# A change to a kernel

A Trainium2 kernel in Tile for eight cores. Each change is traced through the code before it is run; then its result is given, and at the end why.

## The inputs

From the reference program:

~~~python
kernel_name = 'mk_cond_seq_d1_seqx_r4_d685b3'
~~~

The reference program's inputs, by name, type and shape, before any split over the cores:

~~~text
x: bfloat16 [8, 256, 288]
cond_1152: bfloat16 [8, 288]
L0_cond_w_mod: bfloat16 [288, 1728]
L0_cond_b_mod: bfloat16 [1728]
L0_cond_w_qkv: bfloat16 [288, 864]
L0_cond_b_qkv: bfloat16 [864]
L0_cond_g_q: bfloat16 [18]
L0_cond_g_k: bfloat16 [18]
L0_cond_w_proj: bfloat16 [288, 288]
L0_cond_b_proj: bfloat16 [288]
L0_cond_w1: bfloat16 [288, 1152]
L0_cond_b1: bfloat16 [1152]
L0_cond_w2: bfloat16 [1152, 288]
L0_cond_b2: bfloat16 [288]
~~~

## The kernel

This version passes the check below. Lines that stand in the diff are not repeated here, as marked.

~~~python
import math
from concourse import bass, mybir
from concourse.libnrt import PhysicalAddress, get_fabric, logical_to_physical_core_id
F32 = mybir.dt.float32
BF16 = mybir.dt.bfloat16
I32 = mybir.dt.int32
ALU = mybir.AluOpType
ACTF = mybir.ActivationFunctionType
AX = mybir.AxisListType
ET = mybir.EngineType
N_CORES = 8
H = 288
NH = 16
HD = 18
MLP = 1152
KC = 96
NM = MLP // 128
EPS = 1e-6
SAFE_BOUND = 64.0
WA = 2 * H + 32
def input_shard_spec():
    cores = ("core_a", "core_b", "hbm")
    return {"x": (cores, None, None), "cond_1152": (cores, None)}
def bc(ap, dim, n):
    ap = ap.unsqueeze(dim)
    shape = list(ap.shape)
    shape[dim] = n
    return ap.broadcast_to(shape)
def row(ap):
    return ap.rearrange("(o n) -> o n", o=1)
def kp(k):
    return KC + 1 if k == 2 else KC
def kernel(tc, ins, outs):
    nc = tc.nc
    with (
        tc.sbuf_pool(name="sb", bufs=1) as sb,
        tc.sbuf_pool(name="prob", bufs=3) as prob,
        tc.psum_pool(name="ps", bufs=1) as ps,
    ):
        body(tc, nc, ins, outs[0], sb, prob, ps)
def body(tc, nc, ins, out, sb, prob, ps):
    x = ins["x"]
    c = ins["cond_1152"]
    w_mod, b_mod = ins["L0_cond_w_mod"], ins["L0_cond_b_mod"]
    w_qkv, b_qkv = ins["L0_cond_w_qkv"], ins["L0_cond_b_qkv"]
    g_q, g_k = ins["L0_cond_g_q"], ins["L0_cond_g_k"]
    w_proj, b_proj = ins["L0_cond_w_proj"], ins["L0_cond_b_proj"]
    w1, b1 = ins["L0_cond_w1"], ins["L0_cond_b1"]
    w2, b2 = ins["L0_cond_w2"], ins["L0_cond_b2"]
# ... lines 50 to 57 stand in the diff
    gqk = S([1, 2, HD], BF16, "gqk")
    wm = S([KC + 1, 3, 6 * H], BF16, "wm")
    wq = S([KC + 1, 3, 3 * H], BF16, "wq")
    wp = S([73, 4, H], BF16, "wp")
    w1s = S([KC + 1, 3, MLP], BF16, "w1s")
    w2s = S([128, NM, H], BF16, "w2s")
    b2b = S([128, H], BF16, "b2b")
    w_mod_v = w_mod.rearrange("(k p) n -> p k n", p=KC)
# ... lines 66 to 88 stand in the diff
    oT = [S([128, 4, 128], BF16, f"oT{t}") for t in range(2)]
    sT = S([KC + 1, 3], BF16, "sT")
# ... lines 91 to 106 stand in the diff
            fill=0.0, base=0, channel_multiplier=1,
# ... lines 108 to 124 stand in the diff
        rs = S([128, 2], F32, "rs")
        nmr = S([128, 2], F32, "nmr")
        xc = [S([128, H], BF16, f"xc{t}") for t in range(2)]
        for t in range(2):
            dve.bn_stats(out=st[:, t, :], in_=xs[:, t, :])
        for t in range(2):
            dve.bn_aggr(out=mv[:, t, :], in_=st[:, t, :])
# ... lines 132 to 145 stand in the diff
        pool.tensor_scalar(out=nega[:], in0=cT[:], scalar1=-1.0, scalar2=80.0, op0=ALU.mult, op1=ALU.min)
        pool.tensor_tensor(out=ex[:], in0=ebase[:], in1=nega[:], op=ALU.pow)
# ... lines 148 to 173 stand in the diff
                for k in range(3):
                    pe.matmul(
# ... lines 176 to 367 stand in the diff
                    start=False, stop=(k == 3), skip_group_check=True,
                )
        st2 = [S([128, 6], F32, f"st2{t}") for t in range(2)]
# ... lines 371 to 483 stand in the diff
    with tc.collective(replica_groups=[list(range(N_CORES))], shared_outs=[every[:]], sems=2) as cc:
        for arm in tc.SwitchCoreId([ET.Pool, ET.SP]):
            rank = arm.logical % 8
            def peer(r):
                phys = logical_to_physical_core_id(arm.logical - rank + r, arm.node_id_4)
                return PhysicalAddress.from_phys(phys, node_id=arm.node_id_4)
            def mask(a, b):
                return get_fabric().get_dma_mask(a.rid, int(a.se_id), b.rid, int(b.se_id))
            if rank == 0:
                n_eng = sum(bin(mask(peer(r), arm.pa)).count("1") for r in range(1, N_CORES))
                cc.wait_entry_barrier(synchronizes=[every[:]])
                for t in range(2):
                    nc.sync.dma_start(out=out_v[:, t, 0, :], in_=ob[t][:])
                    cc.wait_inc(cc.sems[t], n_eng, acquire=[every[:, t, 1:, :]])
                    nc.sync.dma_start(out=out_v[:, t, 1:, :], in_=every[:, t, 1:, :])
            else:
                dst = peer(0)
                for t in range(2):
                    cc.remote_dma(
                        every[:, t, rank, :], ob[t][:], remote_sem=cc.sems[t],
                        pid=dst.pnc, routing_id=dst.rid, dma_engine_mask=mask(arm.pa, dst),
                    )
~~~

## The check

Each version is built for the chip and then run in the instruction-level simulator with its race detector on. The run must end, and the outputs must be finite and agree with the reference within bounds. A version can fail by a data race, a semaphore race, a deadlock, NaN or inf, wrong values, a read of memory that it has not written, or a refusal by the build. The simulator fills memory that was never written with NaN and refuses most reads of bytes that still belong to an earlier tile. Tile gives a tile its slot at its first write; tiles of one tag take their slots in the order in which the code first writes them, while other ready work may be reordered; a deadlock over slots is found when the kernel is built.

## Change 1, to the kernel above

~~~diff
--- before.py
+++ after.py
@@ -50,8 +50,8 @@
     pe, dve, act, pool = nc.tensor, nc.vector, nc.scalar, nc.gpsimd
     def S(shape, dt, name):
         return sb.tile(shape, dt, name=name)
-    def P(tag, name, shape, dt=F32):
-        return ps.tile(list(shape), dt, name=name, tag=tag, bufs={"S": 2, "o": 1, "m": 1, "x": 2}[tag])
+    def P(bank, name, shape, dt=F32):
+        return ps.tile(list(shape), dt, name=name, offset=2048 * bank)
     tok = [slice(0, 128), slice(128, 256)]
     xs = S([128, 2, H], BF16, "xs")
     cT = S([KC, 3], BF16, "cT")
@@ -66,23 +66,29 @@
     w_qkv_v = w_qkv.rearrange("(k p) n -> p k n", p=KC)
     nc.sync.dma_start(out=xs[:], in_=x.rearrange("o (t p) h -> p (o t) h", p=128))
     nc.sync.dma_start(out=wq[0:KC, :, 0 : 2 * H], in_=w_qkv_v[:, :, 0 : 2 * H])
-    nc.sync.dma_start(out=wm[0:KC, :, 0:WA], in_=w_mod_v[:, :, 0:WA])
+    nc.sync.dma_start(out=wm[KC : KC + 1, 2, :], in_=row(b_mod))
+    nc.sync.dma_start(out=wq[KC : KC + 1, 2, :], in_=row(b_qkv))
+    nc.sync.dma_start(out=gqk[:, 0, :], in_=row(g_q))
+    nc.sync.dma_start(out=gqk[:, 1, :], in_=row(g_k))
     nc.sync.dma_start(out=wq[0:KC, :, 2 * H :], in_=w_qkv_v[:, :, 2 * H :])
     nc.sync.dma_start(out=wm[0:KC, :, WA:], in_=w_mod_v[:, :, WA:])
-    nc.sync.dma_start(out=wp[0:72], in_=w_proj.rearrange("(k p) n -> p k n", p=72))
+    wp_v = w_proj.rearrange("(a b c m) n -> b m a c n", a=2, b=2, c=2)
+    for i in range(2):
+        nc.sync.dma_start(
+            out=wp[36 * i : 36 * i + 36].rearrange("p (a c) n -> p a c n", a=2), in_=wp_v[i]
+        )
     nc.sync.dma_start(out=w1s[0:KC], in_=w1.rearrange("(k p) n -> p k n", p=KC))
     nc.sync.dma_start(out=w2s[:], in_=w2.rearrange("(m p) n -> p m n", p=128))
     nc.sync.dma_start(out=wp[72:73, 3, :], in_=row(b_proj))
     nc.sync.dma_start(out=w1s[KC : KC + 1, 2, :], in_=row(b1))
     nc.sync.dma_start(out=b2b[:], in_=row(b2).broadcast_to([128, H]))
-    warm = S([128, 512], BF16, "warm")
     eps = S([128, 1], F32, "eps")
     ident = S([128, 128], BF16, "ident")
     nhalf = S([128, NH], F32, "nhalf")
     mean128 = S([128, 128], BF16, "mean128")
     one1 = S([1, 1], F32, "one1")
     ebase = S([KC, 3], F32, "ebase")
-    qk = S([128, 2, 2, NH, 32], BF16, "qk")
+    qk = S([128, 2, 2, 2, 8, 32], BF16, "qk")
     va = S([128, 2, NH, HD + 1], BF16, "va")
     xnT = [S([KC + 1, 3, 128], BF16, f"xnT{t}") for t in range(2)]
     xmT = [S([KC + 1, 3, 128], BF16, f"xmT{t}") for t in range(2)]
@@ -91,16 +97,20 @@
     sB = S([KC + 1, 3, 128], BF16, "sB")
     grow = S([1, 4, 32], F32, "grow")
     every = S([128, 2, N_CORES, H], BF16, "every")
+    tiny = S([128, 1], F32, "tiny")
     with tc.manual_schedule(engines={ET.PE, ET.DVE, ET.Activation, ET.Pool}):
         with nc.allow_non_contiguous_dma(reason="288 elements"):
             act.dma_start(out=cT[:], in_=c.rearrange("o (k p) -> p (o k)", p=KC))
-        act.dma_start(out=wm[KC : KC + 1, 2, :], in_=row(b_mod))
-        act.dma_start(out=wq[KC : KC + 1, 2, :], in_=row(b_qkv))
-        pool.dma_start(out=gqk[:, 0, :], in_=row(g_q))
-        pool.dma_start(out=gqk[:, 1, :], in_=row(g_k))
-        dve.memset(warm[:], 1.0 / 128.0)
+        act.dma_start(out=wm[0:KC, :, 0:WA], in_=w_mod_v[:, :, 0:WA])
+        dve.memset(mean128[:], 1.0 / 128.0)
         dve.memset(eps[:], EPS)
         dve.memset(one1[:], 1.0)
+        act.activation(out=tiny[:], in_=eps[:], func=ACTF.Sqrt)
+        dve.memset(wq[KC : KC + 1, 0:2, 0 : 2 * H], 0.0)
+        for t in range(2):
+            dve.memset(xnT[t][KC : KC + 1, 2, :], 1.0)
+        dve.memset(grow[:], 0.0)
+        dve.memset(grow[:, :, 0:1], 1.0)
         pool.memset(ident[:], 1.0)
         pool.affine_select(
             out=ident[:], in_=ident[:], pattern=[[-1, 128]], compare_op=ALU.is_equal,
@@ -108,17 +118,18 @@
         )
         pool.memset(ebase[:], math.e)
         pool.memset(sT[:], 1.0)
-        pool.memset(wq[KC : KC + 1, 0:2, 0 : 2 * H], 0.0)
         pool.memset(nhalf[:], -0.5)
-        dve.memset(mean128[:], 1.0 / 128.0)
-        for t in range(2):
-            dve.memset(xnT[t][KC : KC + 1, 2, :], 1.0)
-        dve.memset(qk[:].rearrange("p a b c d -> p (a b c d)"), 0.0)
-        dummy = P("x", "dummy", [128, 512])
-        def keep_busy(n, dst=None):
+        pool.memset(qk[:].rearrange("p a b c d e -> p (a b c d e)"), 0.0)
+        for half in range(2):
+            pool.memset(qk[:, half, 1].rearrange("p t h d -> p (t h) d")[:, :, 0:1], 1.0)
+        def keep_busy(n, dst, cols=512):
             for _ in range(n):
-                pe.matmul((dst or dummy)[:, 0:512], lhsT=mean128[:], rhs=warm[:], start=True, stop=True, skip_group_check=True)
-        keep_busy(10)
+                pe.matmul(
+                    dst[:, 0:cols], lhsT=mean128[:], rhs=bc(mean128[:], 1, 4)[:, 0 : cols // 128, :],
+                    start=True, stop=True, skip_group_check=True,
+                )
+        busy = P(5, "busy", [128, 512])
+        keep_busy(9, busy)
         st = S([128, 2, 6], F32, "st")
         mv = S([128, 2, 2], F32, "mv")
         sd = S([128, 2], F32, "sd")
@@ -132,14 +143,10 @@
         act.activation(out=sd[:], in_=mv[:, :, 1], func=ACTF.Sqrt, bias=eps[:])
         dve.reciprocal(rs[:], sd[:])
         dve.scalar_tensor_tensor(out=nmr[:], in0=mv[:, :, 0], scalar=-1.0, in1=rs[:], op0=ALU.mult, op1=ALU.mult)
+        act.activation(out=xc[1][:], in_=xs[:, 1, :], func=ACTF.Identity, bias=nmr[:, 1:2], scale=rs[:, 1:2])
         dve.tensor_scalar(
             out=xc[0][:], in0=xs[:, 0, :], scalar1=mv[:, 0, 0:1], scalar2=rs[:, 0:1], op0=ALU.subtract, op1=ALU.mult
         )
-        act.activation(out=xc[1][:], in_=xs[:, 1, :], func=ACTF.Identity, bias=nmr[:, 1:2], scale=rs[:, 1:2])
-        xT_ps = [P("o", "xT0", [KC, 3, 128], BF16), P("m", "xT1", [KC, 3, 128], BF16)]
-        for t in range(2):
-            for k in range(3):
-                pe.transpose(xT_ps[t][:, k, :], xc[t][:, k * KC : (k + 1) * KC], ident[:])
         nega = S([KC, 3], F32, "nega")
         ex = S([KC, 3], F32, "ex")
         sg = S([KC, 3], F32, "sg")
@@ -148,26 +155,42 @@
         dve.tensor_scalar(out=ex[:], in0=ex[:], scalar1=1.0, scalar2=None, op0=ALU.add)
         dve.reciprocal(sg[:], ex[:])
         dve.tensor_tensor(out=sT[0:KC], in0=sg[:], in1=cT[:], op=ALU.mult)
-        pool.tensor_copy(sB[0:KC], bc(sT[0:KC], 2, 128))
-        pool.tensor_copy(sB[KC : KC + 1], bc(sT[KC : KC + 1], 2, 128))
-        wsum = S([KC + 1, 2, 3, NH], F32, "wsum")
-        wc = S([KC + 1, 2, 3, H], BF16, "wc")
-        def centre(s, eng):
-            w4 = wq[:, :, s * H : (s + 1) * H].rearrange("p k (g d) -> p k g d", d=HD)
-            dve.tensor_reduce(out=wsum[:, s], in_=w4, axis=AX.X, op=ALU.add)
-            dve.tensor_scalar(out=wsum[:, s], in0=wsum[:, s], scalar1=1.0 / HD, scalar2=None, op0=ALU.mult)
-            for k in range(3) if eng is pool else (slice(0, 3),):
-                eng.tensor_tensor(
-                    out=wc[:, s, k].rearrange("p g -> p g" if eng is pool else "p k g -> p k g").rearrange(
-                        "p (g d) -> p g d" if eng is pool else "p k (g d) -> p k g d", d=HD),
-                    in0=w4[:, k],
-                    in1=bc(wsum[:, s, k], 2 if eng is pool else 3, HD),
-                    op=ALU.subtract,
-                )
-        centre(1, dve)
+        xT_ps = [P(2 + t, f"xT{t}", [KC, 3, 128], BF16) for t in range(2)]
+        for t in range(2):
+            for k in range(3):
+                pe.transpose(xT_ps[t][:, k, :], xc[t][:, k * KC : (k + 1) * KC], ident[:])
+        wsum = S([KC + 1, 2, 2, 3, 8], F32, "wsum")
+        wneg = S([KC + 1, 2, 2, 3, 8], BF16, "wneg")
+        def means(half, s, eng):
+            a = s * H + half * (H // 2)
+            eng.tensor_reduce(
+                out=wsum[:, half, s], in_=wq[:, :, a : a + H // 2].rearrange("p k (g d) -> p k g d", d=HD),
+                axis=AX.X, op=ALU.add,
+            )
+        tree = S([KC + 1, 3, 8, 12], F32, "tree")
+        def means_scale(half, eng):
+            eng.tensor_scalar(
+                out=wneg[:, half].rearrange("p a b c -> p (a b c)"), in0=wsum[:, half].rearrange("p a b c -> p (a b c)"),
+                scalar1=-1.0 / HD, scalar2=None, op0=ALU.mult,
+            )
+        def means_tree(half, s):
+            a = s * H + half * (H // 2)
+            w = wq[:, :, a : a + H // 2].rearrange("p k (g d) -> p k g d", d=HD)
+            pool.tensor_tensor(out=tree[:, :, :, 0:9], in0=w[:, :, :, 0:9], in1=w[:, :, :, 9:18], op=ALU.add)
+            pool.tensor_tensor(out=tree[:, :, :, 9:12], in0=tree[:, :, :, 0:3], in1=tree[:, :, :, 3:6], op=ALU.add)
+            pool.tensor_tensor(out=tree[:, :, :, 9:12], in0=tree[:, :, :, 9:12], in1=tree[:, :, :, 6:9], op=ALU.add)
+            pool.tensor_tensor(out=tree[:, :, :, 9], in0=tree[:, :, :, 9], in1=tree[:, :, :, 10], op=ALU.add)
+            pool.tensor_tensor(out=wsum[:, half, s], in0=tree[:, :, :, 9], in1=tree[:, :, :, 11], op=ALU.add)
+        for s in (1, 0):
+            means(0, s, dve)
+        means_scale(0, dve)
+        for s in (1, 0):
+            means_tree(1, s)
+        means_scale(1, pool)
+        pool.tensor_copy(sB[:], bc(sT[:], 2, 128))
         modv = S([KC, 12], F32, "modv")
-        def mod_cols(dst, j0, tag):
-            mp = P(tag, f"mod_ps{dst}", [128, 6])
+        def mod_cols(dst, j0, bank):
+            mp = P(bank, f"mod_ps{dst}", [128, 6])
             for j in range(6):
                 a = (j0 + j) * KC
                 w = min(128, 6 * H - a)
@@ -176,192 +199,198 @@
                         mp[0:w, j : j + 1], lhsT=wm[0 : kp(k), k, a : a + w], rhs=sT[0 : kp(k), k : k + 1],
                         start=(k == 0), stop=(k == 2),
                     )
+            return mp
+        def mod_evac(mp, dst):
             dve.tensor_copy(modv[:, dst : dst + 3], mp[0:KC, 0:3])
             dve.tensor_scalar(
                 out=modv[:, dst + 3 : dst + 6], in0=mp[0:KC, 3:6], scalar1=1.0, scalar2=None, op0=ALU.add
             )
-        mod_cols(0, 0, "x")
-        def modulate(dst, src_ps, o, on_act):
-            for k in range(3):
-                sc, sh = modv[:, o + 3 + k : o + 4 + k], modv[:, o + k : o + k + 1]
-                if on_act:
-                    act.activation(out=dst[0:KC, k, :], in_=src_ps[:, k, :], func=ACTF.Identity, bias=sh, scale=sc)
-                else:
-                    dve.tensor_scalar(
-                        out=dst[0:KC, k, :], in0=src_ps[:, k, :], scalar1=sc, scalar2=sh, op0=ALU.mult, op1=ALU.add
-                    )
-        modulate(xnT[0], xT_ps[0], 0, False)
-        modulate(xnT[1], xT_ps[1], 0, True)
-        centre(0, pool)
-        sq = S([128, 2, 2, H], F32, "sq")
+        keep_busy(2, busy)
+        mp = mod_cols(0, 0, 4)
+        keep_busy(4, busy)
+        gg = S([1, HD], F32, "gg")
+        gvec = S([128, 1], F32, "gvec")
+        gmax = S([1, 1], F32, "gmax")
+        unsafe = S([1, 1], I32, "unsafe")
+        dve.scalar_tensor_tensor(
+            out=gg[:], in0=gqk[:, 0, :], scalar=HD**-0.5, in1=gqk[:, 1, :], op0=ALU.mult, op1=ALU.mult
+        )
+        dve.tensor_reduce(out=gmax[:], in_=gg[:], axis=AX.X, op=ALU.max, apply_absolute_value=True)
+        dve.tensor_scalar(
+            out=unsafe[:], in0=gmax[:], scalar1=float(HD), scalar2=SAFE_BOUND, op0=ALU.mult, op1=ALU.is_gt
+        )
+        dve.tensor_copy(grow[:, :, 1 : HD + 1], bc(gg[:], 1, 4))
+        mod_evac(mp, 0)
+        def modulate(dst, src_ps, o, k, on_act):
+            sc, sh = modv[:, o + 3 + k : o + 4 + k], modv[:, o + k : o + k + 1]
+            if on_act:
+                act.activation(out=dst[0:KC, k, :], in_=src_ps[:, k, :], func=ACTF.Identity, bias=sh, scale=sc)
+            else:
+                dve.tensor_scalar(
+                    out=dst[0:KC, k, :], in0=src_ps[:, k, :], scalar1=sc, scalar2=sh, op0=ALU.mult, op1=ALU.add
+                )
+        for k in range(3):
+            modulate(xnT[0], xT_ps[0], 0, k, False)
+            modulate(xnT[1], xT_ps[1], 0, k, True)
+        gv_ps = P(4, "gv_ps", [128, 1])
+        pe.matmul(gv_ps[:], lhsT=grow[:].rearrange("p a b -> p (a b)"), rhs=one1[:], start=True, stop=True)
+        dve.tensor_copy(gvec[:], gv_ps[:])
+        HH = H // 2
+        sq = S([128, 2, 2, 2 * HH], F32, "sq")
         ss = S([128, 2, 2, NH], F32, "ss")
         sdk = S([128, 2, 2, NH], F32, "sdk")
         rqk = S([128, 2, 2, NH], F32, "rqk")
-        qr = S([128, 2, H], BF16, "qr")
-        qk_ps = [P("S", f"qk_ps{t}", [128, 2, 512]) for t in range(2)]
         def heads(ap):
             return ap.rearrange("p (h d) -> p h d", d=HD)
-        def project(t, s):
-            for k in range(3):
-                pe.matmul(
-                    qk_ps[t][:, s, 0:H], lhsT=xnT[t][0 : kp(k), k, :], rhs=wc[0 : kp(k), s, k, :],
-                    start=(k == 0), stop=(k == 2),
-                )
-        def square(t, s):
-            act.activation(out=sq[:, t, s], in_=qk_ps[t][:, s, 0:H], func=ACTF.Square)
-        def sumsq(t, s):
-            dve.tensor_reduce(out=ss[:, t, s], in_=heads(sq[:, t, s]), axis=AX.X, op=ALU.add)
-        def root(t, s):
-            act.activation(out=sdk[:, t, s], in_=ss[:, t, s], func=ACTF.Sqrt, bias=eps[:], scale=1.0 / HD)
-        def norm_k(t):
-            dve.reciprocal(rqk[:, t, 1], sdk[:, t, 1])
+        def project(half, s, pq):
+            a = s * H + half * HH
+            for t in range(2):
+                for k in range(3):
+                    pe.matmul(
+                        pq[:, t * HH : (t + 1) * HH], lhsT=xnT[t][0 : kp(k), k, :], rhs=wq[0 : kp(k), k, a : a + HH],
+                        start=(k == 0), stop=False,
+                    )
+                    pe.matmul(
+                        heads(pq[:, t * HH : (t + 1) * HH]), lhsT=xnT[t][0 : kp(k), k, :],
+                        rhs=bc(wneg[0 : kp(k), half, s, k], 2, HD), start=False, stop=(k == 2),
+                    )
+        def sumsq(eng, half, s):
+            eng.tensor_reduce(out=ss[:, half, s], in_=heads(sq[:, half, s]), axis=AX.X, op=ALU.add)
+        def normed(half, s, pq):
             dve.tensor_tensor(
-                out=qk[:, t, 1, :, 1 : HD + 1], in0=heads(qk_ps[t][:, 1, 0:H]), in1=bc(rqk[:, t, 1], 2, HD), op=ALU.mult
-            )
-        def norm_q(t):
-            pool.tensor_tensor(
-                out=qk[:, t, 0, :, 1 : HD + 1], in0=heads(qr[:, t]), in1=bc(rqk[:, t, 0], 2, HD), op=ALU.mult
-            )
-        project(0, 1)
-        project(1, 1)
-        project(0, 0)
-        project(1, 0)
-        square(0, 1)
-        sumsq(0, 1)
-        square(1, 1)
-        sumsq(1, 1)
-        root(0, 1)
-        norm_k(0)
-        square(0, 0)
-        sumsq(0, 0)
-        root(1, 1)
-        norm_k(1)
-        act.activation(out=qr[:, 0], in_=qk_ps[0][:, 0, 0:H], func=ACTF.Copy)
-        root(0, 0)
-        dve.reciprocal(rqk[:, 0, 0], sdk[:, 0, 0])
-        norm_q(0)
-        square(1, 0)
-        sumsq(1, 0)
-        act.activation(out=qr[:, 1], in_=qk_ps[1][:, 0, 0:H], func=ACTF.Copy)
-        pool.tensor_scalar(out=sdk[:, 1, 0], in0=ss[:, 1, 0], scalar1=1.0 / HD, scalar2=EPS, op0=ALU.mult, op1=ALU.add)
-        pool.tensor_tensor(out=rqk[:, 1, 0], in0=sdk[:, 1, 0], in1=nhalf[:], op=ALU.pow)
-        norm_q(1)
+                out=qk[:, half, s].rearrange("p t h d -> p (t h) d")[:, :, 1 : HD + 1],
+                in0=heads(pq[:, 0 : 2 * HH]), in1=bc(rqk[:, half, s], 2, HD), op=ALU.mult,
+            )
+        kT = S([128, 4, 256], BF16, "kT")
+        qT = S([128, 4, 256], BF16, "qT")
+        def flip(dst, t, s, g):
+            pe.transpose(
+                dst, qk[:, g // 2, s, t, 4 * (g % 2) : 4 * (g % 2) + 4, :].rearrange("p h d -> p (h d)"), ident[:]
+            )
+        def flip_half(half, s, bank, name, ts=(0, 1)):
+            f = P(bank, name, [128, 2, 128 * len(ts)], BF16)
+            for i, t in enumerate(ts):
+                for g in range(2):
+                    flip(f[:, g, tok[i]], t, s, 2 * half + g)
+            return f
+        def evac_k(half, f):
+            dve.tensor_scalar(
+                out=kT[:, 2 * half : 2 * half + 2, :], in0=f[:], scalar1=gvec[:], scalar2=None, op0=ALU.mult
+            )
+        flag = nc.values_load(
+            unsafe[0:1, 0:1], engines=(ET.PE, ET.DVE, ET.Pool), min_val=0, max_val=1,
+            skip_runtime_bounds_check_because="is_gt writes 0 or 1",
+        )
+        with tc.If(flag > 0, preferred_fallthrough_block=False):
+            nmax = S([128, 2, 2, 8], F32, "nmax")
+            for half in range(2):
+                for s in range(2):
+                    pq = P(0, f"f_{half}{s}", [128, 512])
+                    project(half, s, pq)
+                    dve.tensor_copy(sq[:, half, s], pq[:, 0 : 2 * HH])
+                    dve.tensor_tensor(out=sq[:, half, s], in0=sq[:, half, s], in1=sq[:, half, s], op=ALU.mult)
+                    sumsq(dve, half, s)
+                    pool.tensor_scalar(
+                        out=sdk[:, half, s], in0=ss[:, half, s], scalar1=1.0 / HD, scalar2=EPS,
+                        op0=ALU.mult, op1=ALU.add,
+                    )
+                    pool.tensor_tensor(out=rqk[:, half, s], in0=sdk[:, half, s], in1=nhalf[:], op=ALU.pow)
+                    normed(half, s, pq)
+                evac_k(half, flip_half(half, 1, 0, f"f_kT{half}"))
+                fq = flip_half(half, 0, 1, f"f_qT{half}")
+                dve.tensor_copy(qT[:, 2 * half : 2 * half + 2, :], fq[:])
+                for t in range(2):
+                    for h in range(8):
+                        g, j = 2 * half + h // 4, h % 4
+                        fp = P(6 + h % 2, f"f_s{half}{t}{h}", [128, 512])
+                        pe.matmul(
+                            fp[:, 0:256], lhsT=qT[32 * j : 32 * j + 32, g, tok[t]],
+                            rhs=kT[32 * j : 32 * j + 32, g, :], start=True, stop=True,
+                        )
+                        dve.tensor_reduce(
+                            out=nmax[:, half, t, h : h + 1], in_=fp[:, 0:256], axis=AX.X, op=ALU.max, negate=True
+                        )
+            for half in range(2):
+                dve.tensor_copy(qk[:, half, 0, :, :, 0:1], nmax[:, half].unsqueeze(3))
+        pq = {}
+        for half in range(2):
+            for s in (1, 0):
+                pq[half, s] = P([[1, 0], [7, 6]][half][s], f"pq{half}{s}", [128, 512])
+                project(half, s, pq[half, s])
+                act.activation(out=sq[:, half, s], in_=pq[half, s][:, 0 : 2 * HH], func=ACTF.Square)
+                sumsq(dve if half == 0 else dve, half, s)
+        def root(half):
+            act.activation(out=sdk[:, half], in_=ss[:, half], func=ACTF.Sqrt, bias=eps[:], scale=1.0 / HD)
         pool.memset(va[:, :, :, HD : HD + 1], 1.0)
+        root(0)
+        dve.reciprocal(rqk[:, 0], sdk[:, 0])
         for t in range(2):
-            vp = P("x", f"v_ps{t}", [128, H])
+            vp = P(2 + t, f"v_ps{t}", [128, H])
             for k in range(3):
                 pe.matmul(
                     vp[:], lhsT=xnT[t][0 : kp(k), k, :], rhs=wq[0 : kp(k), k, 2 * H : 3 * H],
                     start=(k == 0), stop=(k == 2),
                 )
             act.activation(out=va[:, t, :, 0:HD], in_=heads(vp[:]), func=ACTF.Copy)
-        gate = S([128, 2, H], BF16, "gate")
-        for i, j0 in ((0, 2), (1, 5)):
-            gp = P("m", f"gate_ps{i}", [128, H])
-            for k in range(3):
-                pe.matmul(
-                    gp[:], lhsT=sB[0 : kp(k), k, :], rhs=wm[0 : kp(k), k, j0 * H : (j0 + 1) * H],
-                    start=(k == 0), stop=(k == 2),
-                )
-            act.activation(out=gate[:, i, :], in_=gp[:], func=ACTF.Copy)
-        gg = S([1, HD], F32, "gg")
-        dve.memset(grow[:], 0.0)
-        dve.memset(grow[:, :, 0:1], 1.0)
-        dve.scalar_tensor_tensor(
-            out=gg[:], in0=gqk[:, 0, :], scalar=HD**-0.5, in1=gqk[:, 1, :], op0=ALU.mult, op1=ALU.mult
-        )
-        dve.tensor_copy(grow[:, :, 1 : HD + 1], bc(gg[:], 1, 4))
-        gv_ps = P("o", "gv_ps", [128, 1])
-        pe.matmul(gv_ps[:], lhsT=grow[:].rearrange("p a b -> p (a b)"), rhs=one1[:], start=True, stop=True)
-        gvec = S([128, 1], F32, "gvec")
-        dve.tensor_copy(gvec[:], gv_ps[:])
-        gmax = S([1, 1], F32, "gmax")
-        unsafe = S([1, 1], I32, "unsafe")
-        dve.tensor_reduce(out=gmax[:], in_=gg[:], axis=AX.X, op=ALU.max, apply_absolute_value=True)
-        dve.tensor_scalar(
-            out=unsafe[:], in0=gmax[:], scalar1=float(HD), scalar2=SAFE_BOUND, op0=ALU.mult, op1=ALU.is_gt
-        )
-        dve.memset(qk[:, :, 1, :, 0:1], 1.0)
-        qT = [S([128, 4, 128], BF16, f"qT{t}") for t in range(2)]
-        kT = S([128, 4, 256], BF16, "kT")
-        def flip(dst, t, s, g):
-            pe.transpose(dst, qk[:, t, s, 4 * g : 4 * g + 4, :].rearrange("p h d -> p (h d)"), ident[:])
-        def make_kT():
-            kT_ps = P("m", "kT_ps", [128, 4, 256], BF16)
-            for t in range(2):
-                for g in range(4):
-                    flip(kT_ps[:, g, tok[t]], t, 1, g)
-            for g in (0, 2):
-                dve.tensor_scalar(
-                    out=kT[:, g : g + 2, :], in0=kT_ps[:, g : g + 2, :], scalar1=gvec[:], scalar2=None, op0=ALU.mult
-                )
-        def make_qT(t):
-            qT_ps = P("o", f"qT_ps{t}", [128, 4, 128], BF16)
-            for g in range(4):
-                flip(qT_ps[:, g, :], t, 0, g)
-            dve.tensor_copy(qT[t][:], qT_ps[:])
-        flag = nc.values_load(unsafe[0:1, 0:1], min_val=0, max_val=1)
-        with tc.If(flag > 0):
-            nmax = S([128, 2, NH], F32, "nmax")
-            make_kT()
-            for t in range(2):
-                make_qT(t)
-                for g in range(4):
-                    for half in range(2):
-                        fp = P("S", f"f_ps{g}{t}{half}", [128, 2, 512])
-                        for i in range(2):
-                            j = 2 * half + i
-                            pe.matmul(
-                                fp[:, i, 0:256], lhsT=qT[t][32 * j : 32 * j + 32, g, :],
-                                rhs=kT[32 * j : 32 * j + 32, g, :], start=True, stop=True,
-                            )
-                        h0 = 4 * g + 2 * half
-                        dve.tensor_reduce(
-                            out=nmax[:, t, h0 : h0 + 2], in_=fp[:, :, 0:256], axis=AX.X, op=ALU.max, negate=True
-                        )
-            dve.tensor_copy(qk[:, :, 0, :, 0:1], nmax[:].unsqueeze(3))
-        x1 = [P("x", f"x1_{t}", [128, 512]) for t in range(2)]
-        on = [S([128, NH, HD], BF16, f"on{t}") for t in range(2)]
-        steps = [(t, gp, jp) for t in range(2) for gp in range(2) for jp in range(2)]
+        root(1)
+        act.activation(out=tiny[:], in_=eps[:], func=ACTF.Exp)
+        normed(0, 1, pq[0, 1])
+        normed(0, 0, pq[0, 0])
+        busy = P(5, "busy1", [128, 512])
+        keep_busy(4, busy)
+        kf = flip_half(0, 1, 0, "kT_psA")
+        evac_k(0, kf)
+        qf = flip_half(0, 0, 1, "qT_psA0", (0,))
+        act.activation(out=qT[:, 0:2, tok[0]], in_=qf[:], func=ACTF.Copy)
+        dve.reciprocal(rqk[:, 1], sdk[:, 1])
+        steps = [(t, gp, jp) for gp in range(2) for t in range(2) for jp in range(2)]
         sp, pt, op = {}, {}, {}
         def scores(n):
             t, gp, jp = steps[n]
-            sp[n] = P("S", f"s_ps{n}", [128, 2, 2, 2, 128])
+            sp[n] = P(2 + 2 * (n % 2), f"s_ps{n}", [128, 2, 2, 2, 128])
             for gi in range(2):
                 for kt in range(2):
                     for ji in range(2):
                         j, g = 2 * jp + ji, 2 * gp + gi
                         pe.matmul(
                             sp[n][:, ji, gi, kt, :], lhsT=kT[32 * j : 32 * j + 32, g, tok[kt]],
-                            rhs=qT[t][32 * j : 32 * j + 32, g, :], start=True, stop=True,
+                            rhs=qT[32 * j : 32 * j + 32, g, tok[t]], start=True, stop=True,
                         )
         def expo(n):
             pt[n] = prob.tile([128, 2, 2, 2, 128], BF16, name="pt")
             act.activation(out=pt[n][:], in_=sp[n][:], func=ACTF.Exp)
         def attend(n):
             t, gp, jp = steps[n]
-            if n % 4 == 0:
-                op[t] = P("o", f"o_ps{t}", [128, NH, HD + 1])
+            if t not in op:
+                op[t] = P(t, f"o_ps{t}", [128, 2, 2, 2, 2, HD + 1])
             for ji in range(2):
                 for gi in range(2):
-                    h = 4 * (2 * gp + gi) + 2 * jp + ji
+                    h = 8 * gp + 4 * gi + 2 * jp + ji
                     for kt in range(2):
                         pe.matmul(
-                            op[t][:, h, :], lhsT=pt[n][:, ji, gi, kt, :], rhs=va[:, kt, h, :],
+                            op[t][:, gp, gi, jp, ji, :], lhsT=pt[n][:, ji, gi, kt, :], rhs=va[:, kt, h, :],
                             start=(kt == 0), stop=(kt == 1),
                         )
-        rec = [S([128, NH], F32, f"rec{t}") for t in range(2)]
-        def normalise(t):
-            dve.reciprocal(rec[t][:], op[t][:, :, HD])
-            dve.tensor_tensor(out=on[t][:], in0=op[t][:, :, 0:HD], in1=bc(rec[t][:], 2, HD), op=ALU.mult)
-        def out_T(t):
-            oT_ps = P("m", f"oT_ps{t}", [72, 4, 128], BF16)
-            for k in range(4):
-                pe.transpose(oT_ps[:, k, :], on[t][:, 4 * k : 4 * k + 4, :].rearrange("p h d -> p (h d)"), ident[:])
-            dve.tensor_copy(oT[t][0:72], oT_ps[:])
-        def proj(t):
+        rec = [S([128, 4, 2, 2], F32, f"rec{t}") for t in range(2)]
+        on = [S([128, 4, 2, 2, HD], BF16, f"on{t}") for t in range(2)]
+        def normalise(n):
+            t, gp, jp = steps[n]
+            i = 2 * gp + jp
+            dve.reciprocal(rec[t][:, i], op[t][:, gp, :, jp, :, HD])
+            dve.tensor_tensor(
+                out=on[t][:, i], in0=op[t][:, gp, :, jp, :, 0:HD], in1=bc(rec[t][:, i], 3, HD), op=ALU.mult
+            )
+        def out_T(t, lo, hi, bank):
+            f = P(bank, f"oT_ps{t}{lo}", [72, hi - lo, 128], BF16)
+            for i in range(lo, hi):
+                pe.transpose(f[:, i - lo, :], on[t][:, i].rearrange("p a b d -> p (a b d)"), ident[:])
+            dve.tensor_copy(oT[t][0:72, lo:hi], f[:])
+        x1 = {}
+        def residual(t):
+            x1[t] = P(6 + t, f"x1_{t}", [128, 512])
             pe.matmul(x1[t][:, 0:H], lhsT=ident[:], rhs=xs[:, t, :], start=True, stop=False, skip_group_check=True)
-            for k in range(4):
+        def proj(t, lo, hi):
+            for k in range(lo, hi):
                 n = 73 if k == 3 else 72
                 pe.matmul(
                     x1[t][:, 0:H], lhsT=oT[t][0:n, k, :], rhs=wp[0:n, k, :],
@@ -371,113 +400,148 @@
         mv2 = [S([128, 2], F32, f"mv2{t}") for t in range(2)]
         rs2 = [S([128, 1], F32, f"rs2{t}") for t in range(2)]
         xc2 = [S([128, H], BF16, f"xc2{t}") for t in range(2)]
+        dg = [S([128, 128], BF16, f"dg{t}") for t in range(2)]
         def norm2(t):
             dve.bn_stats(out=st2[t][:], in_=x1[t][:, 0:H])
             dve.bn_aggr(out=mv2[t][:], in_=st2[t][:])
-            pool.tensor_scalar(out=rs2[t][:], in0=mv2[t][:, 1:2], scalar1=EPS, scalar2=None, op0=ALU.add)
-            pool.tensor_tensor(out=rs2[t][:], in0=rs2[t][:], in1=nhalf[:, 0:1], op=ALU.pow)
+            pool.tensor_scalar(out=rs2[t][:], in0=mv2[t][:, 1:2], scalar1=EPS, scalar2=-0.5, op0=ALU.add, op1=ALU.pow)
             dve.tensor_scalar(
-                out=xc2[t][:], in0=x1[t][:, 0:H], scalar1=mv2[t][:, 0:1], scalar2=rs2[t][:],
-                op0=ALU.subtract, op1=ALU.mult,
-            )
-        def mlp_T(t):
-            xT2 = P("m", f"xT2_{t}", [KC, 3, 128], BF16)
-            for k in range(3):
-                pe.transpose(xT2[:, k, :], xc2[t][:, k * KC : (k + 1) * KC], ident[:])
-            modulate(xmT[t], xT2, 6, False)
+                out=xc2[t][:], in0=x1[t][:, 0:H], scalar1=mv2[t][:, 0:1], scalar2=None, op0=ALU.subtract
+            )
+            dve.tensor_scalar(out=dg[t][:], in0=ident[:], scalar1=rs2[t][:], scalar2=None, op0=ALU.mult)
+        def mlp_T(t, banks):
+            f = [P(banks[i], f"xT2_{t}{i}", [KC, 2, 128]) for i in range(2)]
+            for k in (0, 2, 1):
+                pe.matmul(
+                    f[k // 2][:, k % 2, :], lhsT=xc2[t][:, k * KC : (k + 1) * KC], rhs=dg[t][:], start=True, stop=True
+                )
+            for k in (0, 2, 1):
+                dst, src = xmT[t][0:KC, k, :], f[k // 2][:, k % 2, :]
+                sc, sh = modv[:, 9 + k : 10 + k], modv[:, 6 + k : 7 + k]
+                if k == 2:
+                    act.activation(out=dst, in_=src, func=ACTF.Identity, bias=sh, scale=sc)
+                else:
+                    dve.tensor_scalar(out=dst, in0=src, scalar1=sc, scalar2=sh, op0=ALU.mult, op1=ALU.add)
         hT = [S([128, NM, 128], BF16, f"hT{t}") for t in range(2)]
         hp = {}
-        parts = [(0, 5), (5, 4)]
-        def up(t, i):
-            m0, n = parts[i]
-            hp[t, i] = P("S", f"h_ps{t}{i}", [128, 5, 128])
-            for m in range(n):
+        def up(t, i, bank):
+            hp[t, i] = P(bank, f"h_ps{t}{i}", [128, 3, 128])
+            for m in range(3):
                 for k in range(3):
                     pe.matmul(
-                        hp[t, i][:, m, :], lhsT=w1s[0 : kp(k), k, (m0 + m) * 128 : (m0 + m + 1) * 128],
+                        hp[t, i][:, m, :], lhsT=w1s[0 : kp(k), k, (3 * i + m) * 128 : (3 * i + m + 1) * 128],
                         rhs=xmT[t][0 : kp(k), k, :], start=(k == 0), stop=(k == 2),
                     )
         def gelu(t, i):
-            m0, n = parts[i]
-            act.activation(out=hT[t][:, m0 : m0 + n, :], in_=hp[t, i][:, 0:n, :], func=ACTF.Gelu_apprx_tanh)
+            act.activation(out=hT[t][:, 3 * i : 3 * i + 3, :], in_=hp[t, i][:], func=ACTF.Gelu_apprx_tanh)
         ob = [S([128, H], BF16, f"ob{t}") for t in range(2)]
+        def down_bias(t):
+            pe.matmul(x1[t][:, 0:H], lhsT=mean128[:], rhs=b2b[:], start=False, stop=False, skip_group_check=True)
         def down(t, i):
-            m0, n = parts[i]
-            if i == 0:
-                pe.matmul(x1[t][:, 0:H], lhsT=mean128[:], rhs=b2b[:], start=False, stop=False, skip_group_check=True)
-            for m in range(m0, m0 + n):
+            for m in range(3 * i, 3 * i + 3):
                 pe.matmul(
                     x1[t][:, 0:H], lhsT=hT[t][:, m, :], rhs=w2s[:, m, :],
                     start=False, stop=(m == NM - 1), skip_group_check=True,
                 )
-        fill = x1[1]
-        tiny = S([128, 1], F32, "tiny")
-        make_kT()
-        make_qT(0)
-        act.activation(out=tiny[:], in_=eps[:], func=ACTF.Exp)
+        gate = S([128, 2, H], BF16, "gate")
+        def gates(i, j0, bank):
+            gp = P(bank, f"gate_ps{i}", [128, H])
+            for k in range(3):
+                pe.matmul(
+                    gp[:], lhsT=sB[0 : kp(k), k, :], rhs=wm[0 : kp(k), k, j0 * H : (j0 + 1) * H],
+                    start=(k == 0), stop=(k == 2),
+                )
+            return gp
         scores(0)
         expo(0)
         scores(1)
         expo(1)
-        make_qT(1)
-        mod_cols(6, 9, "m")
+        qf = flip_half(0, 0, 0, "qT_psA1", (1,))
+        dve.tensor_copy(qT[:, 0:2, tok[1]], qf[:])
+        normed(1, 1, pq[1, 1])
+        normed(1, 0, pq[1, 0])
         for t in range(2):
             pool.memset(oT[t][:], 1.0)
             pool.memset(xmT[t][KC : KC + 1, 2, :], 1.0)
+        scores(2)
+        expo(2)
+        attend(0)
+        kf = flip_half(1, 1, 6, "kT_psB")
+        evac_k(1, kf)
+        qf = flip_half(1, 0, 7, "qT_psB")
+        dve.tensor_copy(qT[:, 2:4, :], qf[:])
+        scores(3)
+        expo(3)
+        attend(1)
+        mp = mod_cols(6, 9, 6)
+        mod_evac(mp, 6)
+        normalise(0)
+        gp0 = gates(0, 2, 7)
+        dve.tensor_copy(gate[:, 0, :], gp0[:])
+        scores(4)
+        expo(4)
+        attend(2)
+        gp1 = gates(1, 5, 6)
+        dve.tensor_copy(gate[:, 1, :], gp1[:])
         dve.tensor_tensor(out=wp[0:72, 0:3], in0=wp[0:72, 0:3], in1=bc(gate[0:72, 0, :], 1, 3), op=ALU.mult)
         dve.tensor_tensor(out=wp[0:73, 3], in0=wp[0:73, 3], in1=gate[0:73, 0, :], op=ALU.mult)
-        for m in range(4):
+        pool.tensor_tensor(out=b2b[:], in0=b2b[:], in1=gate[:, 1, :], op=ALU.mult)
+        for m in range(3, NM):
             pool.tensor_tensor(out=w2s[:, m, :], in0=w2s[:, m, :], in1=gate[:, 1, :], op=ALU.mult)
-        attend(0)
-        scores(2)
-        expo(2)
-        keep_busy(2, fill)
-        attend(1)
-        scores(3)
-        expo(3)
-        keep_busy(2, fill)
-        dve.tensor_tensor(out=w2s[:, 4:9], in0=w2s[:, 4:9], in1=bc(gate[:, 1, :], 1, 5), op=ALU.mult)
-        attend(2)
-        scores(4)
-        expo(4)
-        keep_busy(2, fill)
-        attend(3)
+        normalise(1)
+        residual(0)
+        fill = P(7, "fill", [128, 512])
         scores(5)
         expo(5)
-        normalise(0)
-        out_T(0)
-        proj(0)
-        norm2(0)
-        pool.tensor_tensor(out=b2b[:], in0=b2b[:], in1=gate[:, 1, :], op=ALU.mult)
+        attend(3)
         keep_busy(1, fill)
-        attend(4)
+        normalise(2)
+        dve.tensor_tensor(out=w2s[:, 0:3], in0=w2s[:, 0:3], in1=bc(gate[:, 1, :], 1, 3), op=ALU.mult)
         scores(6)
         expo(6)
+        attend(4)
         keep_busy(1, fill)
-        attend(5)
+        normalise(3)
+        normalise(4)
         scores(7)
         expo(7)
-        mlp_T(0)
-        keep_busy(1, fill)
+        attend(5)
+        residual(1)
+        normalise(5)
+        out_T(0, 0, 4, 0)
+        proj(0, 0, 4)
+        norm2(0)
+        attend(6)
+        normalise(6)
+        out_T(1, 0, 3, 2)
+        proj(1, 0, 3)
         act.activation(out=tiny[:], in_=eps[:], func=ACTF.Gelu_apprx_tanh)
-        attend(6)
-        up(0, 0)
+        mlp_T(0, (0, 3))
         attend(7)
-        normalise(1)
+        up(0, 0, 4)
+        normalise(7)
         gelu(0, 0)
-        up(0, 1)
+        up(0, 1, 5)
+        out_T(1, 3, 4, 2)
+        proj(1, 3, 4)
         gelu(0, 1)
-        out_T(1)
-        proj(1)
         norm2(1)
+        up(0, 2, 0)
+        gelu(0, 2)
+        down_bias(0)
         down(0, 0)
         down(0, 1)
-        act.activation(out=ob[0][:], in_=x1[0][:, 0:H], func=ACTF.Copy)
-        mlp_T(1)
-        for i in range(2):
-            up(1, i)
-            gelu(1, i)
-        for i in range(2):
+        mlp_T(1, (2, 3))
+        up(1, 0, 4)
+        down(0, 2)
+        gelu(1, 0)
+        up(1, 1, 5)
+        dve.tensor_copy(ob[0][:], x1[0][:, 0:H])
+        gelu(1, 1)
+        up(1, 2, 1)
+        gelu(1, 2)
+        down_bias(1)
+        for i in range(3):
             down(1, i)
         dve.tensor_copy(ob[1][:], x1[1][:, 0:H])
     out_v = out.rearrange("r (t p) h -> p t r h", p=128)
~~~

### Trace

1. Inventory, in diff order.
 - `P(bank, ...)`: PSUM tiles are pinned at `offset=2048 * bank` instead of taking tag slots.
 - Loads: bias rows and `gqk` move to sync, `wm[0:KC, :, 0:WA]` moves to act, `wp` is loaded by two permuted DMAs. `warm` goes and `qk` becomes `[128, half, s, t, 8, 32]`.
 - Memsets move between engines; `tiny` is allocated earlier.
 - `keep_busy` reads a broadcast of `mean128`.
 - `wc` is replaced by `wneg`, with `means`, `means_tree` and `tree`; `project` accumulates both.
 - The `If` uses three engines and has its own projection.
 - Attention order is gp, t, jp; `on`, `rec` and `op` have new shapes.
 - `norm2` uses `dg`; `mlp_T` uses matmul; the MLP is in three parts; the tail order is new.

2. Do pinned banks overlap in lifetime? Early part:
 - Bank 5: `busy`, last written by `keep_busy(4, busy)`, then `busy1`, then scores(1).
 - Banks 2 and 3: `xT`, read by `modulate`, then `v_ps`, then `scores(0)`.
 - Bank 4: `mod_ps0`, read by `mod_evac(mp, 0)`, then `gv_ps`, copied to `gvec`, then scores(1).
 - Banks 0, 1, 6, 7: branch tiles, each consumed before its successor, then `pq` as (0,1)→0, (0,0)→1, (1,1)→6, (1,0)→7.
 - `kT_psA` takes 0 after `normed(0, 1, ...)`; `qT_psA0` takes 1 after `normed(0, 0, ...)`.
 Every last reader is written before the next first writer.

3. Attention and tail banks. A score tile is 2·2·2·128·4 = 4096 bytes: even n takes banks 2-3, odd n 4-5.
 - Bank 0: `qT_psA1`, copied, then `o_ps0` from attend(0), last read by normalise(5), then `oT_ps00`, `xT2_00`, `h_ps02`.
 - Bank 1: `o_ps1` from attend(2), last read by normalise(7), then `h_ps12`.
 - Bank 6: `kT_psB`, `mod_ps6`, `gate_ps1`, `x1_0`. Bank 7: `qT_psB`, `gate_ps0`, `fill`, `x1_1`. The last `keep_busy(1, fill)` precedes `residual(1)`.
 - Bank 2: scores(6) is read by expo(6) before `out_T(1, 0, 3, 2)`; then `oT_ps13`, `xT2_10`. Bank 3: `xT2_01`, then `xT2_11`.
 - Banks 4 and 5: expo(7), then `h_ps00`, `h_ps01`, each read by its gelu before `up(1, 0, 4)` and `up(1, 1, 5)`.
 No slot cycle is visible.

4. `prob` has three buffers: expo(0), (1), (2) precede attend(0). Then expo(3) follows attend(0), expo(4) attend(1), and expo(7) attend(4). Three suffice.

5. Do accumulation groups clear each other? In `project`, t=0 runs six matmuls through its stop before t=1 starts in columns 144:288. The second start clears the bank's bits, not data, as the Trainium skill's PSUM page states, and t=0 adds nothing more. `attend` finishes each head's kt pair before the next start. In `mlp_T` every group is a single matmul. `x1_t` has one start in `residual` and its bank has no other tile afterwards. Consistent.

6. Row tiles: `scores` uses j = 2jp+ji, and each ji spans 2·2·128·4 = 2048 bytes, its own bank. Two different row tiles therefore write different banks, as the PSUM page demands. In the branch, heads alternate banks 6 and 7, and a reuse waits on the reduce.

7. Centring algebra: `wneg[half, s, k, g]` = -sum/18, and its broadcast over 18 columns adds -x·mean. That equals projecting centred weights. Row 96 for k=2 holds `b_qkv`; rows 96 of k=0,1 are zeroed by `dve.memset(wq[KC : KC + 1, 0:2, 0 : 2 * H], 0.0)` before `means` reads all 97 partitions. `means_tree`: 18 fold to 9, columns 9:12 hold three sums of three, then 9+10, then +11. All 18 are counted. bf16 rounding of a small mean is mild.

8. Head layout: `project` puts t·144 + h·18 + d in `pq`, so `heads` yields 16 rows (t, h), matching `"p t h d -> p (t h) d"`. `flip` takes half g//2 and heads 4(g%2) onwards, so g=3 means heads 12..15. `attend` uses h = 8gp+4gi+2jp+ji: n=0 gives 0,4,1,5; n=7 gives 10,14,11,15. kT and qT are indexed alike.

9. Is `wp` permuted to match? `on[t][:, i]` with i = 2gp+jp flattens (gi, ji, d) to 72. A weight row is a·144 + b·72 + c·36 + m, with a=gp, b=gi, c=jp, m=ji·18+d. The DMA puts b·36+m on the partition and 2a+c in the free dimension. For head 13 (gp1, gi1, jp0, ji1), d=0, the source row is 234 = 144+72+0+18, partition 54, column 2; `on` has i=2 and row 36+18 = 54. It matches. Bias row 72 of column 3 meets the ones row of `oT`.

10. Late operands: `out_T(1, 0, 3, 2)` needs i=0,1,2, from n=2,3,6, all normalised. `out_T(1, 3, 4, 2)` follows normalise(7). `w2s` is gated over 0:3 by dve and 3:9 by pool, each once; `b2b` once, before `down_bias`.

11. Does `mlp_T` write what it reads? f[0] gets k=0,1; f[1] gets k=2 at slot 0, and only slot 0 is read. xc2ᵀ·diag(rs2) scales each token. A bf16 `rs2` costs about 2⁻⁹ relative.

12. The branch: `engines=(ET.PE, ET.DVE, ET.Pool)`. Its body issues matmuls, transposes, dve and pool work only: `evac_k` is dve and no activation appears. `qk` column 0 for q is zero there, then takes `nmax`; the key column is 1. `normed` rewrites only 1:19 later.

13. Legality: every pool operand lies in SBUF (`wq`, `tree`, `ss`, `sdk`, `mv2`, `w2s`). `scalar2=-0.5, op1=ALU.pow` on pool is a new form; pow on pool already ran through `tensor_tensor`. Whether the builder takes a `[128, 4, 128]` rhs with a `[128, 512]` output in `keep_busy` is not shown; counts are equal at 512. The Trainium skill does not say.

14. Space: `warm`, `wc` and `qr` leave (about 5.6 KB); `tree`, `wneg` and `dg` add about 1.9 KB. `tiny` is never read. `gqk` and `cT` are loaded before use through tracked dependencies.

15. Forecast: the riskiest new access is the first `attend` write into bank 0 after several tenants; it is closed by `dve.tensor_copy(qT[:, 0:2, tok[1]], qf[:])` before it. Only the unseen builder rules of step 13 remain, so a pass is expected, with a build refusal as the main alternative.

Verdict before the run: it passes the check (chance of passing: 78 in 100).

### Result

The version was refused by the build.

~~~text
AssertionError: tensor_scalar on nc.gpsimd: op0=add and op1=pow must each be one of bypass, add, subtract, mult, max, min, is_equal, is_gt, is_ge, is_le, is_lt, the Pool engine's TENSOR_SCALAR op set (neuron-cc: NCC_IXCG966 "Instruction engine check failed (Pool)"; a bit-vector op pair is a Vector-engine-only form there, NCC_IBIR766). not_equal and the bit-vector ops run on nc.vector.tensor_scalar; divide, pow, mod and abs_max on neither engine's tensor_scalar
~~~

## Trying a fix

Step 13 of the trace named this form and left it open: `scalar2=-0.5, op0=ALU.add, op1=ALU.pow` in `norm2`, issued as `pool.tensor_scalar`. The message refuses exactly op0=add with op1=pow, since pow is outside the Pool TENSOR_SCALAR set. Pow has to go back to `tensor_tensor` against `nhalf`.

~~~diff
--- before.py
+++ after.py
@@ -405,5 +405,6 @@
             dve.bn_stats(out=st2[t][:], in_=x1[t][:, 0:H])
             dve.bn_aggr(out=mv2[t][:], in_=st2[t][:])
-            pool.tensor_scalar(out=rs2[t][:], in0=mv2[t][:, 1:2], scalar1=EPS, scalar2=-0.5, op0=ALU.add, op1=ALU.pow)
+            pool.tensor_scalar(out=rs2[t][:], in0=mv2[t][:, 1:2], scalar1=EPS, scalar2=None, op0=ALU.add)
+            pool.tensor_tensor(out=rs2[t][:], in0=rs2[t][:], in1=nhalf[:, 0:1], op=ALU.pow)
             dve.tensor_scalar(
                 out=xc2[t][:], in0=x1[t][:, 0:H], scalar1=mv2[t][:, 0:1], scalar2=None, op0=ALU.subtract
~~~

The two instructions are those of the kernel that passed, and `nhalf` is still filled with -0.5, so this refusal goes. But `rqk` for the branch also uses `nhalf[:]` of shape [128, 16] against `sdk[:, half, s]`, which has 16 columns, so it fits. The refusal may hide later ones: other new forms are the `means_tree` adds, the four-dimensional accesses, the broadcast `rhs` and the pinned banks, none of them built past this line yet. Chance of passing: 62 in 100.

The patched version was refused by the build.

~~~text
ValueError: Unable to balance aps with more than 3 dims for APs wp_108 and L0_cond_w_proj with shapes [36, 4, 1, 288] and [36, 2, 2, 288]; aps [[1152, 36], [288, 4], [1, 1], [1, 288]] and [[288, 36], [41472, 2], [10368, 2], [1, 288]]
Generated at kernel.py:77
ant_traceback:   File "test.py", line 546, in test_kernel
_ret = kernel(tc, ins, outs)
File "kernel.py", line 40, in kernel
body(tc, nc, ins, outs[0], sb, prob, ps)
File "kernel.py", line 77, in body
nc.sync.dma_start(
I-120:  SP DMACopy wait:S[DMAHW2_88]>=16 out=[sym_ap(wp_108)] in=[sym_ap(L0_cond_w_proj)] queue=qSPDynamicHW mode=Copy oob_is_err=True cce_op=AluOpType.bypass single_packet=False ant_dge_precooked=False  update:S[DMAHW2_88]+=16 layer=timed_kernel
~~~

### A second try, on top of the first

The `pow` refusal of the first try is gone; the build now shows a fault that it hid. The message names the `wp` load: wp_108 as [36, 4, 1, 288] against `L0_cond_w_proj` as [36, 2, 2, 288], more than 3 dims to balance. A row of `w_proj` is 288 elements, so m steps 288, a steps 144 · 288 = 41472 and c steps 36 · 288 = 10368. Because 2 · 10368 is not 41472, a and c cannot merge, and with n the source needs four dims. The `wp_v[i]` loads in the change set it off. Each DMA must drop one dim. Fixing both b and a leaves m, c, n, [36, 2, 288] on both sides; c lands in columns 2a and 2a+1, so the permutation of step 9 stays. The other printed loads need at most three dims.

~~~diff
--- before.py
+++ after.py
@@ -73,9 +73,8 @@
     nc.sync.dma_start(out=wq[0:KC, :, 2 * H :], in_=w_qkv_v[:, :, 2 * H :])
     nc.sync.dma_start(out=wm[0:KC, :, WA:], in_=w_mod_v[:, :, WA:])
-    wp_v = w_proj.rearrange("(a b c m) n -> b m a c n", a=2, b=2, c=2)
+    wp_v = w_proj.rearrange("(a b c m) n -> b a m c n", a=2, b=2, c=2)
     for i in range(2):
-        nc.sync.dma_start(
-            out=wp[36 * i : 36 * i + 36].rearrange("p (a c) n -> p a c n", a=2), in_=wp_v[i]
-        )
+        for j in range(2):
+            nc.sync.dma_start(out=wp[36 * i : 36 * i + 36, 2 * j : 2 * j + 2, :], in_=wp_v[i, j])
     nc.sync.dma_start(out=w1s[0:KC], in_=w1.rearrange("(k p) n -> p k n", p=KC))
     nc.sync.dma_start(out=w2s[:], in_=w2.rearrange("(m p) n -> p m n", p=128))
~~~

Four loads of [36, 2, 288] cover 72 partitions and four columns once each, and both sides have three dims. Head 13 still reads source row 234 into partition 54, column 2. Two more DMAs join the sync queue, and their writes to `wp` are tracked. The message comes from a load printed long before `norm2`, so it was likely raised after the body was traced; slots over the pinned banks, races and values remain unproven. Chance of passing: 73 in 100.

The patched version passed the check.

The pass bears out both causes: each message names its own lines, and each is gone once those are changed. The patch cures both faults for the check, with values and load coverage kept; the patched version was not run on a chip. It gives up only the fused add and `pow`, and one load per 36-partition block, which is now two. No printed place needs the same mending.

## Why change 1 failed

Two build rules decide the case, and both come from the messages. An op must stand in the op set of the instruction that carries it on that engine; `pow` stands in neither engine's `tensor_scalar` set. Before the change, the add and the power in `norm2` were two Pool instructions, with the power in a `tensor_tensor`.

The second rule concerns a DMA: the build balances at most 3 dims between its two sides, after dims that run on from each other have merged. The old load of `wp` used `"(k p) n -> p k n"`, three dims on either side. Swapping b and c in the row order left a and c with b's stride between them, so the source no longer folded to three.

On a chip. The build refuses this version, so no program exists and nothing reaches a chip.

The trace in hindsight. Step 13 went wrong. It singled out the right line, "`scalar2=-0.5, op1=ALU.pow` on pool is a new form", then let it go with "pow on pool already ran through `tensor_tensor`". That assumed that an op accepted by one instruction is accepted by another on the same engine. The printed code argued for caution: every `pow` that stays, and the one removed from `norm2`, is a `tensor_tensor`, and a whole tile `nhalf` is kept to hold the constant -0.5. That is a hint, not proof; the set itself appears only in the message.

Step 9 proved where each `wp` row lands, and that holds, but it never counted the dims of the load. Step 15 then left only the builder rules of step 13 open, so the load was outside its doubt. Step 13 rightly left the broadcast rhs of `keep_busy` open; it stands unchanged in the patched version, and the pass shows that the build takes it.

To carry over. When a change fuses two instructions into one `tensor_scalar`, check each op against that instruction's own op set on that engine; `pow` accepted in a Pool `tensor_tensor` says nothing of `tensor_scalar`. When it permutes a DMA, count the dims left on each side after merging, as well as the addresses.
